# A change to a kernel

A Trainium2 kernel in raw Bass. Each change is traced through the code before it is run; then its result is given, and at the end why.

## The inputs

From the reference program:

~~~python
kernel_name = 'mk_gnn_preln_d2_gnn_r64_57b8d2'
~~~

The reference program's inputs, by name, type and shape:

~~~text
x: float32 [100000, 64]
src: int32 [25000]
dst: int32 [25000]
edge_attr_32: float32 [25000, 32]
L0_gnn_W_conv: float32 [64, 64]
L0_gnn_b_conv: float32 [64]
L0_gnn_W_res: float32 [64, 64]
L0_gnn_b_res: float32 [64]
L0_gnn_gamma: float32 [64]
L0_gnn_beta: float32 [64]
L1_gnn_W_m1: float32 [160, 80]
L1_gnn_b_m1: float32 [80]
L1_gnn_W_m2: float32 [80, 64]
L1_gnn_b_m2: float32 [64]
L1_gnn_W_c1: float32 [128, 96]
L1_gnn_b_c1: float32 [96]
L1_gnn_W_c2: float32 [96, 64]
L1_gnn_b_c2: float32 [64]
~~~

## The kernel

This version passes the check below. Parts that the changes do not touch are left out, as marked.

~~~python
from contextlib import ExitStack
import concourse.bass as bass
from concourse import mybir
F32 = mybir.dt.float32
BF16 = mybir.dt.bfloat16
I32 = mybir.dt.int32
ALU = mybir.AluOpType
ACT = mybir.ActivationFunctionType
AX = mybir.AxisListType.X
P = 128
D = 64
DE = 32
EJ = 4
EW = EJ * D
ER = 2 * EJ
EC = ER * D
EG = P * EJ
R = 16
RD = R * D
# ... lines 20 to 28 left out
XS = 6
CS = 3
RS = 4
MS = 8
class Stage:
    def __init__(self, sem, incs=1):
        self.sem, self.incs = sem, incs
    def after(self, step, k=None):
        return step * self.incs + (self.incs if k is None else k)
    def part(self, eng, step, k):
        if step >= 0:
            eng.wait_ge(self.sem, step * self.incs + k)
    def done(self, eng, step):
        self.part(eng, step, self.incs)
class Slots:
    def __init__(self, sems, incs=16):
        self.sems, self.incs = sems, incs
    def of(self, step):
        return self.sems[step % len(self.sems)]
    def after(self, step):
        return (step // len(self.sems) + 1) * self.incs
    def done(self, eng, step):
        if step >= 0:
            eng.wait_ge(self.of(step), self.after(step))
    def all_done(self, eng, steps):
# ... lines 54 to 62 stand in the diff
    assert PT * R + NS * STEP == N and PT <= P and NG == NS and PT * EJ + NG * EG == E
    assert N < 1 << 20 and NS % 2 == 0
    S = NS + 1
    G = NG + 1
    PAIRS = NS // 2 + 1
    H1, H2 = 80, 96
    with ExitStack() as ctx:
        def sb(name, shape, dt=F32):
            return ctx.enter_context(nc.sbuf_tensor(name, shape, dt))
        def pb(name):
            return ctx.enter_context(nc.psum_tensor(name, [P, 2 * HALF], F32))
        def sem(name):
            return ctx.enter_context(nc.semaphore(name))
        def stage(name, incs=1):
            return Stage(sem(name), incs)
        def slots(name, n, incs=16):
            return Slots([sem(f"{name}{q}") for q in range(n)], incs)
# ... lines 80 to 86 left out
        ident = sb("ident", [P, P])
# ... lines 88 to 90 left out
        ones16 = sb("ones16", [D + 1, P], BF16)
# ... lines 92 to 94 left out
        at = {}
        c0 = 0
        for name, n in PACKED:
            at[name] = packed[:, c0:c0 + n]
            c0 += n
# ... lines 100 to 106 stand in the diff
        bn = sb("bn", [P, 2, D])
        bn2 = sb("bn2", [P, 2])
        edge_idx = sb("edge_idx", [P, 2, G * EJ], I32)
        src_idx, dst_idx = edge_idx[:, 0, :], edge_idx[:, 1, :]
# ... lines 111 to 116 left out
        hT = sb("hT", [P, RD])
        rT = [sb(f"rT{q}", [P, RD]) for q in range(2)]
# ... lines 119 to 133 left out
        agg = sb("agg", [P, G * EW])
        xe = [sb(f"xe{q}", [P, EC]) for q in range(4)]
        ec = [sb(f"ec{q}", [P, EC]) for q in range(4)]
        esq = [sb(f"esq{q}", [P, EC]) for q in range(2)]
        rr = [sb(f"rr{q}", [P, EC]) for q in range(6)]
# ... lines 139 to 141 left out
        sums = [sb(f"sums{q}", [D + 1, EG]) for q in range(2)]
        heT = [sb(f"heT{q}", [P, EG]) for q in range(2)]
        inv = [sb(f"inv{q}", [P, EJ]) for q in range(2)]
        ragg = [sb(f"ragg{q}", [P, EW]) for q in range(2)]
        aggsq = [sb(f"aggsq{q}", [P, EW]) for q in range(2)]
        same = [sb(f"same{q}", [P, EG]) for q in range(2)]
# ... lines 148 to 163 stand in the diff
        bnw = heT[0][:, :].rearrange("p (i d) -> p i d", d=D)
        W = [pb(f"banks{i}") for i in range(4)]
        def bank(i):
            return W[i // 2][:, (i % 2) * HALF:(i % 2 + 1) * HALF]
# ... lines 168 to 173 left out
        s_c = sem("pool_constants")
        s_m = sem("vector_memsets")
        s_v = sem("vector_setup")
        s_b = sem("vector_bias_parts")
        s_put = sem("put_indices_ready")
# ... lines 179 to 184 stand in the diff
        A_ss = stage("squares_summed")
        A_inv = stage("deviations_inverted", NEWTON + 1)
# ... lines 187 to 221 left out
        B_rb = stage("r_normed")
# ... lines 223 to 225 left out
        B_ss = stage("x2_squares_summed")
# ... lines 227 to 230 left out
        B_ht = stage("h2T_copied", 2)
        B_c = stage("c_product", 2)
        B_cg = stage("c_gelu", 2)
        B_o = stage("out_product", 2)
        B_og = stage("out_gelu", 2)
# ... lines 236 to 253 stand in the diff
        C_g2 = stage("message2_gelu")
# ... lines 255 to 262 stand in the diff
        def dense_rows(a, s):
            if s < NS:
                return a[s * STEP:(s + 1) * STEP, :].rearrange("(p r) d -> p (r d)", r=R)
            return a[main:N, :].rearrange("(p r) d -> p (r d)", r=R)
        def nodes_of(s):
# ... lines 268 to 273 stand in the diff
            return 0 <= s < S
        def is_group(g):
            return 0 <= g < G
        def blocks(a, p):
            return a if p == P else a.rearrange("f (k n) -> f k n", n=P)[:, :, 0:p]
        def rows(a):
            return a.rearrange("p (r d) -> p r d", d=D)
        def side(a, k):
            return a.rearrange("p (j s d) -> p j s d", s=2, d=D)[:, :, k, :]
        def per_row(a, n=D):
            return a.unsqueeze(2).broadcast_to([a.shape[0], a.shape[1], n])
        def cols(a, w):
            return a.unsqueeze(1).broadcast_to([a.shape[0], w, a.shape[1]])
        def agg_of(g, p):
            return agg[0:p, g * EW:(g + 1) * EW]
# ... lines 289 to 292 left out
        def _(sp):
            def load_x(s):
                A_ctr.done(sp, s - XS)
                p = nodes_of(s)
                sp.dma_start(xt[s % XS][0:p, :], dense_rows(x, s)).then_inc(A_x.of(s), 16)
# ... lines 298 to 354 left out
            def store_edge_r(n):
# ... lines 356 to 358 left out
                sp.dma_start(edge_r[g][0:p, :], rr[n % 6][0:p, :]).then_inc(E_st.of(n), 16)
# ... lines 360 to 380 left out
            def load_rows(s):
                if s < XS:
                    sp.wait_ge(A_ctr.sem, A_ctr.after(S - 1))
                B_st.done(sp, s - XS)
                p = nodes_of(s)
                sp.dma_start(xt[s % XS][0:p, :], dense_rows(x, s)).then_inc(B_x.of(s), 16)
            def load_r(s):
                if s < 2:
                    sp.wait_ge(A_rsq.sem, A_rsq.after(S - 1))
# ... lines 390 to 392 left out
                sp.dma_start(blocks(rT[s % 2][:, :], p), blocks(r_rows[s], p)).then_inc(B_r.of(s), 16)
            def store_final(s):
                sp.wait_ge(B_fin.sem, B_fin.after(s))
# ... lines 396 to 402 stand in the diff
                    sp.wait_ge(E_stat.sem, E_stat.after(G - 1))
                p = edges_of(g)
                sp.dma_start(xe[g % 4][0:p, :], edge_x[g][0:p, :]).then_inc(C_ld.of(g), 16)
# ... lines 406 to 416 stand in the diff
                    sp.wait_ge(E_scan.sem, E_scan.after(G - 1))
                elif g < MS:
                    sp.wait_ge(B_rt.sem, B_rt.after(S - 1))
                    sp.wait_ge(B_t.sem, B_t.after(S - 1))
                    sp.wait_ge(B_y.sem, B_y.after(S - 1))
                load_same(mask[g % MS], prev_row, g, g, 0, P, C_sm)
            def stash_agg(g0, g1):
                for g in range(g0, g1):
                    p = edges_of(g)
                    sp.wait_ge(G_a.of(g), G_a.after(g))
                    sp.dma_start(edge_agg[g][0:p, :], agg_ring[g % RS][0:p, :]).then_inc(Y_st.of(g), 16)
# ... lines 428 to 434 left out
            for i in range(PAIRS + 1):
                a = 2 * i
                for s in (a + 2, a + 3):
                    if is_step(s):
                        load_r(s)
# ... lines 440 to 447 stand in the diff
                        store_final(s)
                    if i > 0 and is_step(s + XS):
                        load_rows(s + XS)
                due = min(G, max(stashed, 3 * (i - 16)))
                stash_agg(stashed, due)
                stashed = due
            for i in range(PAIRS + 1):
                a = 2 * i
                due = min(G, stashed + 3)
                stash_agg(stashed, due)
                stashed = due
                if i == 0:
# ... lines 460 to 466 stand in the diff
            C_put.all_done(sp, G)
        @block.gpsimd
        def _(pool):
            A = nc.gpsimd
            A.memset(ident[:, :], 0.0).then_inc(s_c, 1)
# ... lines 472 to 474 left out
            pool.wait_ge(s_c, 1)
            A.affine_select(out=ident[:, :], in_=ident[:, :], compare_op=ALU.not_equal, fill=1.0,
                            base=0, pattern=[[-1, P]], channel_multiplier=1).then_inc(s_c, 1)
# ... lines 478 to 487 left out
            def gather_x(n):
                g = group_of(n)
                p = edges_of(g)
# ... lines 491 to 503 stand in the diff
                    scatter(agg_rows, idx_of(put_first, g, j, p), agg_of(g, p)[:, j * D:(j + 1) * D], G_p.of(n))
            def gather_agg(g):
# ... lines 506 to 510 left out
            def put_final(g):
                p = edges_of(g)
                C_put.done(pool, g - 4)
                pool.wait_ge(C_fin.sem, C_fin.after(g))
# ... lines 515 to 522 left out
            pool.wait_ge(s_zero, 16 * S)
# ... lines 524 to 532 left out
        def _(dve):
# ... lines 534 to 544 left out
                def done(ins):
                    k[0] += 1
                    ins.then_inc(st.sem, 1)
                    st.part(dve, step, k[0])
# ... lines 549 to 593 left out
            def subtract_mean(tile, source, total, st, step, k):
                V.tensor_reduce(total, rows(source), AX, ALU.add).then_inc(st.sem, 1)
                st.part(dve, step, k)
                V.scalar_tensor_tensor(out=rows(tile), in0=per_row(total), scalar=-1.0 / D, in1=rows(source),
                                       op0=ALU.mult, op1=ALU.add).then_inc(st.sem, 1)
            def relu_scale(tile, source, deviation, st):
                V.scalar_tensor_tensor(out=tile, in0=source, scalar=0.0, in1=per_row(deviation), op0=ALU.max,
                                       op1=ALU.mult).then_inc(st.sem, 1)
            def dstat(i, s, p):
                return stat[0:p, i, (s % 2) * R:(s % 2 + 1) * R]
            def estat(i, g, p):
                return stat[0:p, i, 2 * R + (g % 2) * ER:2 * R + (g % 2 + 1) * ER]
            dve.wait_ge(s_m, 1)
            def center(s):
                p = nodes_of(s)
                dve.wait_ge(A_x.of(s), A_x.after(s))
# ... lines 610 to 612 left out
            for i in range(PAIRS):
# ... lines 614 to 622 left out
                for s in pair:
                    p = nodes_of(s)
                    t_ = rows(xc[s % CS][0:p, :])
# ... lines 626 to 628 left out
            def edge_center(n):
                p = edges_of(group_of(n))
                dve.wait_ge(E_x.of(n), E_x.after(n))
# ... lines 632 to 634 left out
            def edge_score(n):
                p = edges_of(group_of(n))
                t_ = ec[n % 4][0:p, :]
# ... lines 638 to 640 left out
                V.tensor_tensor(rows(prod[0:p, :]), side(t_, 0), side(t_, 1), ALU.mult).then_inc(E_sc.sem, 1)
                dve.wait_ge(E_sc.sem, E_sc.after(n, 1))
                E_exp.done(dve, n - 2)
                V.tensor_reduce(score[n % 2][0:p, :], rows(prod[0:p, :]), AX, ALU.add).then_inc(E_sc.sem, 1)
            def edge_weight(n):
# ... lines 646 to 652 stand in the diff
                dve.wait_ge(E_wt.sem, E_wt.after(n))
                dve.wait_ge(E_sm.of(n), E_sm.after(n))
# ... lines 655 to 657 left out
                V.tensor_tensor_scan(sums[n % 2][:, 0:c][:, ::-1], same[n % 2][0:D + 1, 0:c][:, ::-1],
                                     bank(4 + n % 2)[0:D + 1, 0:c][:, ::-1], carry,
                                     ALU.mult, ALU.add).then_inc(E_scan.sem, 1)
            def edge_finish(n):
# ... lines 662 to 667 left out
                here = rows(agg_of(g, p))
                V.reciprocal(i_, acc[:, :, D]).then_inc(E_f.sem, 1)
                dve.wait_ge(E_f.sem, E_f.after(n, 1))
                V.tensor_tensor(i_, i_, first[0:p, g * EJ:(g + 1) * EJ], ALU.mult).then_inc(E_f.sem, 1)
                dve.wait_ge(E_f.sem, E_f.after(n, 2))
# ... lines 673 to 679 stand in the diff
                for n in (a, b):
                    if is_group(n):
# ... lines 682 to 699 left out
            def link(ins):
                c[0] += 1
                ins.then_inc(s_bnd, 1)
                dve.wait_ge(s_bnd, c[0])
            dve.wait_ge(A_relu.sem, A_relu.after(S - 1))
            dve.wait_ge(A_rsq.sem, A_rsq.after(S - 1))
# ... lines 706 to 710 left out
            dve.wait_ge(E_stat.sem, E_stat.after(G - 1))
# ... lines 712 to 720 left out
            link(V.tensor_tensor(bn[:, 0, :], bn_in[:, 0, :], y_, ALU.mult))
            link(V.tensor_tensor(tmp, mean, bn[:, 0, :], ALU.mult))
            link(V.tensor_tensor(bn[:, 1, :], bn_in[:, 1, :], tmp, ALU.subtract))
            for k in range(2):
# ... lines 725 to 730 stand in the diff
                dve.wait_ge(B_x.of(s), B_x.after(s))
                dve.wait_ge(B_rt.sem, B_rt.after(s))
                V.tensor_tensor(here, W[0][0:p, :], here, ALU.add).then_inc(B_f.sem, 1)
# ... lines 734 to 738 left out
            def final_rows(s):
                p = nodes_of(s)
                here = xt[s % XS][0:p, :]
                dve.wait_ge(B_og.sem, B_og.after(s))
                dve.wait_ge(B_y.sem, B_y.after(s))
                V.tensor_tensor(here, here, gout[s % 2][0:p, :], ALU.add).then_inc(B_fin.sem, 1)
            def add_h2(s):
                p = nodes_of(s)
                here = xt[s % XS][0:p, :]
                dve.wait_ge(B_h.sem, B_h.after(s))
                V.tensor_tensor(here, here, xc[s % CS][0:p, :], ALU.add).then_inc(B_y.sem, 1)
            for i in range(PAIRS + 1):
# ... lines 751 to 763 left out
                for s in pair:
                    p = nodes_of(s)
                    t_ = rows(xc[s % CS][0:p, :])
                    relu_scale(t_, t_, dstat(3, s, p), B_h)
                if a in pair:
                    add_h2(a)
                if is_step(a - 1):
# ... lines 771 to 812 stand in the diff
                dve.wait_ge(C_sm.of(g), C_sm.after(g))
                C_c.done(dve, g - 4)
                C_ms.done(dve, g - 1)
                carry = pairT[(g - 1) % 4][D:P, EG - 1:EG] if g else 0.0
                V.tensor_tensor_scan(pairT[g % 4][D:P, 0:c_], mask[g % MS][D:P, 0:c_], m2T[g % 2][D:P, 0:c_], carry,
# ... lines 818 to 829 stand in the diff
                if is_group(a - 4):
# ... lines 831 to 843 stand in the diff
                    sum_squares(estat(1, g, p), esq[g % 2][0:p, :], C_sq, g, C_ss)
                if pair:
                    invert(i, P, 2 * R, 2 * R + ER * len(pair), C_inv, C_ss, pair[-1])
# ... lines 847 to 855 stand in the diff
            act.wait_ge(s_w, 16)
            def square(s, ready, summed, st):
# ... lines 858 to 860 left out
                A.activation(sq[s % 2][0:p, :], xc[s % CS][0:p, :], ACT.Square).then_inc(st.sem, 1)
            def copy_hT(s, ready, taken, st):
                p = nodes_of(s)
                for b in range(2):
# ... lines 865 to 868 left out
                    A.activation(blocks(hT[:, c], p), blocks(src_bank[:, c], p), ACT.Copy).then_inc(st.sem, 1)
# ... lines 870 to 901 left out
            def edge_square(n, p, ready, summed, st):
                ready.done(act, n)
                summed.done(act, n - 2)
                A.activation(esq[n % 2][0:p, :], ec[n % 4][0:p, :], ACT.Square).then_inc(st.sem, 1)
# ... lines 906 to 941 left out
            def norm_r(s):
# ... lines 943 to 948 left out
                A.activation(blocks(rb[s % 2][:, :], p), blocks(rT[s % 2][:, :], p), ACT.Identity,
                             bias=bn2[:, 1:2], scale=bn2[:, 0:1]).then_inc(B_rb.sem, 1)
# ... lines 951 to 957 left out
            def gelu_out(s, b):
# ... lines 959 to 962 left out
                A.activation(gout[s % 2][0:p, c], bank(6 + b)[0:p, :], ACT.Gelu).then_inc(B_og.sem, 1)
            def copy_h2T(s, b):
# ... lines 965 to 968 left out
                A.activation(blocks(hT[:, c], p), blocks(W[1][:, c], p), ACT.Copy).then_inc(B_ht.sem, 1)
# ... lines 970 to 972 left out
            for i in range(PAIRS + 1):
# ... lines 974 to 998 left out
                    gelu_out(q, 1)
                if is_step(b + 2):
# ... lines 1001 to 1015 stand in the diff
                C_m2.done(act, g - 2)
                A.activation(m1T[g % 2][0:H1, 0:c], bank(5)[0:H1, 0:c], ACT.Gelu, bias=bm1[:, :]).then_inc(C_g1.sem, 1)
            def edge_gelu2(g):
# ... lines 1019 to 1037 stand in the diff
                if is_group(p):
                    copy_edge(p)
                if is_group(u):
                    edge_gelu_c(u)
                if is_group(p):
# ... lines 1043 to 1064 stand in the diff
            pe.wait_ge(s_c, 2)
            pe.wait_ge(s_w, 16)
            b_res = bias16[:, 0, :, :].rearrange("p r d -> p (r d)")
            b_out = bias16[:, 1, :, :].rearrange("p r d -> p (r d)")
            def transpose_h(s, b, to, st):
                p = nodes_of(s)
                for i in range(4):
                    c = (4 * b + i) * P
                    ins = T.transpose(to[:, c:c + p], xc[s % CS][0:p, c:c + P], ident[0:p, 0:p])
                ins.then_inc(st.sem, 1)
# ... lines 1075 to 1089 left out
            def transpose_weighted(n):
# ... lines 1091 to 1093 left out
                for j in range(EJ):
                    ins = T.transpose(bank(4 + n % 2)[0:D + 1, j:p * EJ:EJ], weighted[n % 2][0:p, j, :],
                                      ident[0:p, 0:p])
                ins.then_inc(E_wt.sem, 1)
            def conv_product(n):
# ... lines 1099 to 1101 left out
                if n < 2:
                    pe.wait_ge(A_ht.sem, A_ht.after(S - 1))
                for j in range(EJ):
                    ins = T.matmul(bank(n % 2)[0:p, j * (D + 1):(j + 1) * (D + 1)], sums[n % 2][:, j:p * EJ:EJ],
                                   wconv[:, :], start=(j == 0), stop=(j == EJ - 1))
                ins.then_inc(E_acc.sem, 1)
            def transpose_edges(n):
# ... lines 1109 to 1111 left out
                for j in range(EJ):
                    ins = T.transpose(bank(6)[:, j * P:j * P + p], ec[n % 4][0:p, j * P:(j + 1) * P], ident[0:p, 0:p])
# ... lines 1114 to 1156 left out
            def transpose_r(s):
# ... lines 1158 to 1162 left out
                for k in range(K):
                    ins = T.transpose(W[0][0:p, k * P:(k + 1) * P], rb[s % 2][:, k * P:k * P + p], ident[:, :])
# ... lines 1165 to 1171 left out
            def c_product(s, b):
# ... lines 1173 to 1178 left out
                for i in range(2):
                    ins = T.matmul(blocks(bank(4 + i)[0:H2, :], p), wc1_node[i * D:i * D + D, :],
                                   blocks(hT[i * D:i * D + D, b * HALF:(b + 1) * HALF], p), start=True, stop=True)
                ins.then_inc(B_c.sem, 1)
            def out_product(s, b):
                p = nodes_of(s)
                to = bank(6 + b)
# ... lines 1186 to 1190 left out
                T.matmul(to[0:p, :], ones16[:, 0:p], b_out, start=False, stop=True).then_inc(B_o.sem, 1)
# ... lines 1192 to 1215 left out
            def fill_transpose(g):
                p = edges_of(g)
                C_fs.done(pe, g - 1)
                if g == 0:
                    pe.wait_ge(B_f.sem, B_f.after(S - 1, 1))
# ... lines 1221 to 1283 stand in the diff
                if is_group(p):
                    transpose_pair(p)
                if is_group(u):
                    edge_c(u)
                if is_group(p):
# ... lines 1289 to 1320 stand in the diff
    out = {name: np.zeros((P, n), np.float32) for name, n in PACKED}
    for h in (slice(0, D), slice(D, P)):
        out["wres2"][h, h] = a["L0_gnn_W_res"]
        out["wc1_node"][h, :] = a["L1_gnn_W_c1"][0:D]
        out["bres2"][h, 0] = a["L0_gnn_b_res"]
        out["bc2"][h, 0] = a["L1_gnn_b_c2"]
    out["wc1"][:, :] = a["L1_gnn_W_c1"]
    out["wm2"][0:80, D:P] = a["L1_gnn_W_m2"]
    out["wconv"][0:D, 0:D] = a["L0_gnn_W_conv"]
# ... lines 1330 to 1338 stand in the diff
    out["bn_in"][:, 0:D] = a["L0_gnn_gamma"]
    out["bn_in"][:, D:2 * D] = a["L0_gnn_beta"]
# ... lines 1341 to 1343 left out
    return np.concatenate([out[name] for name, _ in PACKED], axis=1)
def edge_layout(src, dst):
    import numpy as np
    E = len(src)
    G = -(-E // EG)
# ... lines 1349 to 1352 left out
    idx = np.zeros((P, 4, G, EJ), np.int32)
# ... lines 1354 to 1359 left out
_INS = ["x", "src", "dst", "edge_attr_32", "L0_gnn_W_conv", "L0_gnn_b_conv", "L0_gnn_W_res", "L0_gnn_b_res",
        "L0_gnn_gamma", "L0_gnn_beta", "L1_gnn_W_m1", "L1_gnn_b_m1", "L1_gnn_W_m2", "L1_gnn_b_m2",
        "L1_gnn_W_c1", "L1_gnn_b_c1", "L1_gnn_W_c2", "L1_gnn_b_c2"]
def kernel(**inputs):
    import numpy as np
# ... lines 1365 to 1371 stand in the diff
    for name, a in laid.items():
        a = np.ascontiguousarray(a)
# ... lines 1374 to 1379 left out
~~~

## The check

Each version is built for the chip and then run in the instruction-level simulator with its race detector on. The run must end, and the outputs must be finite and agree with the reference within bounds. A version can fail by a data race, a semaphore race, a deadlock, NaN or inf, wrong values, a read of memory that it has not written, or a refusal by the build. The simulator fills memory that was never written with NaN and refuses most reads of bytes that still belong to an earlier tile.

## Change 1, to the kernel above

~~~diff
--- before.py
+++ after.py
@@ -54,9 +54,9 @@
         for s in range(max(0, steps - len(self.sems)), steps):
             self.done(eng, s)
 def program(nc, t, out):
-    x, ea = t["x"], t["edge_attr_32"]
+    x, eaT = t["x"], t["edge_attr_t"]
     N = x.shape[0]
-    E = ea.shape[0]
+    E = eaT.shape[1]
     NS = N // STEP
     PT = (N - NS * STEP) // R
     NG = E // EG
@@ -100,7 +100,7 @@
         wres2, wc1_node, wc1, wm2 = at["wres2"], at["wc1_node"], at["wc1"], at["wm2"][0:H1, :]
         wconv = at["wconv"][0:D + 1, :]
         wc2 = at["wc2"][0:H2, :]
-        wm1_dst, wm1_rest = at["wm1_dst"][0:D, :], at["wm1_rest"][0:D + DE, :]
+        wm1, wm1_edge = at["wm1"], at["wm1_edge"]
         bres2, bm1, bm2, bc1, bc2 = at["bres2"], at["bm1"][0:H1, :], at["bm2"], at["bc1"][0:H2, :], at["bc2"]
         bn_in = at["bn_in"].rearrange("p (k d) -> p k d", k=2)
         bias_in = at["bias_in"][0:D + 1, :].rearrange("p (k d) -> p k d", k=2)
@@ -148,16 +148,15 @@
         mask = [same[0], same[1]] + [t_[:, q * EG:(q + 1) * EG] for t_ in (rb[0], rb[1], xc[0]) for q in range(2)]
         ga = [weighted[q][:, :, :].rearrange("p j d -> p (j d)")[:, 0:EW] for q in range(2)]
         ga += [prod, sb("ga3", [P, EW])]
-        hsrc = [sb(f"hsrc{q}", [P, EJ, D + DE]) for q in range(2)]
-        hdst = [ragg[q] for q in range(2)]
         fillT = sums
-        restT = [hT[:, q * EG:(q + 1) * EG] for q in range(2)]
+        fill_b = sb("fill_b", [D + 1, 2 * D])
+        attr = sb("attr", [P, EG])
         m1T, m2T = heT, rr[4:6]
         ecT = [rT[0][:, q * EG:(q + 1) * EG] for q in range(2)]
+        outT = [rT[1][:, q * EG:(q + 1) * EG] for q in range(2)]
         pairT = [sq[q // 2][:, (q % 2) * EG:(q % 2 + 1) * EG] for q in range(4)]
         x_ring = [sb(f"x_ring{q}", [P, EC]) for q in range(2)] + [gout[0][:, 0:EC], gout[0][:, EC:2 * EC]]
         agg_ring = [sb(f"agg_ring{q}", [P, EW]) for q in range(RS)]
-        eadd = aggsq
         bncol = sb("bncol", [P, 2])
         bnz = sb("bnz", [P, 2, D])
         bne = sb("bne", [P, 2, D])
@@ -179,6 +178,8 @@
         s_zero = sem("agg_rows_zeroed")
         s_bnd = sem("bn_vector")
         s_bnp = sem("bn_summed")
+        s_scaled = sem("agg_scaled")
+        s_fill = sem("fill_constants")
         A_x = slots("x_loaded", XS)
         A_ctr = stage("centered", 2)
         A_sq = stage("squared")
@@ -236,18 +237,20 @@
         B_fin = stage("final_row_ready")
         B_st = slots("final_rows_stored", XS)
         C_ld = slots("edge_rows_loaded", 4, 48)
-        C_ea = slots("edge_attr_loaded", 2)
+        C_ea = slots("edge_attr_loaded", 4)
         C_sm = slots("same_prev_loaded", MS)
         C_ft = stage("agg_transposed")
         C_fs = stage("agg_filled")
-        C_fb = stage("fill_transposed")
-        C_f = stage("edge_x2_centered", 7)
+        C_ra = stage("edge_r_scaled")
+        C_as = stage("edge_x2_summed")
+        C_xd = stage("dst_x2_copied")
+        C_f = stage("edge_x2_centered", 2)
         C_sq = stage("edge_x2_squared")
         C_ss = stage("edge_x2_squares_summed")
         C_inv = stage("edge_x2_deviations_inverted", NEWTON + 1)
-        C_h = stage("edge_h2_ready", 3)
-        C_t = stage("edge_h2_transposed", 2)
-        C_tc = stage("edge_h2T_copied", 2)
+        C_h = stage("edge_h2_ready", 2)
+        C_t = stage("edge_h2_transposed")
+        C_tc = stage("edge_h2T_copied")
         C_m1 = stage("message1_product")
         C_g1 = stage("message1_gelu")
         C_m2 = stage("message2_product")
@@ -255,8 +258,9 @@
         C_ms = stage("messages_summed")
         C_c = stage("edge_c_product")
         C_cg = stage("edge_c_gelu")
-        C_o = stage("edge_out_product")
-        C_og = stage("edge_out_gelu")
+        C_o = stage("pair_out_product")
+        C_og = stage("pair_out_gelu")
+        C_bt = stage("pair_out_transposed")
         C_fin = stage("dst_final_ready")
         C_put = slots("final_rows_scattered", 4, 16 * EJ)
         main = NS * STEP
@@ -268,6 +272,8 @@
             return P if s < NS else PT
         def edges_of(g):
             return P if g < NG else PT
+        def pair_shape(k):
+            return (P, EG) if 2 * k + 1 < G else (D, edges_of(2 * k) * EJ)
         def group_of(n):
             return G - 1 - n
         def is_step(s):
@@ -396,7 +402,7 @@
                 p = nodes_of(s)
                 sp.dma_start(dense_rows(out, s), xt[s % XS][0:p, :]).then_inc(B_st.of(s), 16)
             def load_edges(g):
-                C_h.done(sp, g - 4)
+                C_as.done(sp, g - 4)
                 sp.wait_ge(Y_st.of(g), Y_st.after(g))
                 if g < 4:
                     E_st.all_done(sp, G)
@@ -406,11 +412,10 @@
                 sp.dma_start(rr[g % 4][0:p, :], edge_r[g][0:p, :]).then_inc(C_ld.of(g), 16)
                 sp.dma_start(ga[g % 4][0:p, :], edge_agg[g][0:p, :]).then_inc(C_ld.of(g), 16)
             def load_attr(g):
-                C_t.part(sp, g - 2, 1)
-                p = edges_of(g)
-                sp.dma_start(hsrc[g % 2][0:p, :, D:D + DE],
-                             ea[g * EG:g * EG + p * EJ, :].rearrange("(p j) d -> p j d", j=EJ))\
-                  .then_inc(C_ea.of(g), 16)
+                C_m1.done(sp, g - 4)
+                c = edges_of(g) * EJ
+                q = (g % 4) * DE
+                sp.dma_start(attr[q:q + DE, 0:c], eaT[:, g * EG:g * EG + c]).then_inc(C_ea.of(g), 16)
             def load_prev(g):
                 C_ms.done(sp, g - MS)
                 if g < 2:
@@ -440,8 +445,8 @@
                 if i == PAIRS - 1:
                     for g in range(2):
                         load_prev(g)
+                    for g in range(4):
                         load_attr(g)
-                    for g in range(4):
                         load_edges(g)
                 for s in (a - 2, a - 1):
                     if is_step(s):
@@ -460,7 +465,7 @@
                     for g in range(2, 4):
                         load_prev(g)
                 for g, do in ((a + 4, load_prev), (a + 5, load_prev), (a + 4, load_edges), (a + 5, load_edges),
-                              (a + 2, load_attr), (a + 3, load_attr)):
+                              (a + 4, load_attr), (a + 5, load_attr)):
                     if is_group(g):
                         do(g)
             B_st.all_done(sp, S)
@@ -491,13 +496,14 @@
                 X_st.done(pool, n - RS)
                 waits_end()
                 for j in range(EJ):
-                    for k, idx in enumerate((src_idx, dst_idx)):
+                    for k, idx in enumerate((dst_idx, src_idx)):
                         c = (2 * j + k) * D
                         gather(x_ring[n % RS][0:p, c:c + D], x, idx_of(idx, g, j, p), G_x.of(n))
             def put_agg(n):
                 g = group_of(n)
                 p = edges_of(g)
                 G_p.done(pool, n - 4)
+                pool.wait_ge(s_scaled, 1 + (n + 7) // 8)
                 pool.wait_ge(E_f.sem, E_f.after(n, 3))
                 waits_end()
                 for j in range(EJ):
@@ -646,7 +652,7 @@
                 p = edges_of(group_of(n))
                 w = weighted[n % 2]
                 dve.wait_ge(E_exp.sem, E_exp.after(n))
-                V.tensor_tensor(w[0:p, :, 0:D], side(ec[n % 4][0:p, :], 0), per_row(w[0:p, :, D]), ALU.mult)\
+                V.tensor_tensor(w[0:p, :, 0:D], side(ec[n % 4][0:p, :], 1), per_row(w[0:p, :, D]), ALU.mult)\
                  .then_inc(E_w.sem, 1)
             def edge_scan(n):
                 c = edges_of(group_of(n)) * EJ
@@ -673,7 +679,7 @@
                 V.tensor_tensor(here, acc[:, :, 0:D], per_row(i_), ALU.mult).then_inc(E_f.sem, 1)
                 dve.wait_ge(E_f.sem, E_f.after(n, 3))
                 E_stat.done(dve, n - 2)
-                V.tensor_tensor(rows(ragg[n % 2][0:p, :]), here, side(rr[n % 6][0:p, :], 1), ALU.mult)\
+                V.tensor_tensor(rows(ragg[n % 2][0:p, :]), here, side(rr[n % 6][0:p, :], 0), ALU.mult)\
                  .then_inc(E_f.sem, 1)
             for i in range(PAIRS + 2):
                 a, b = 2 * i, 2 * i + 1
@@ -725,6 +731,20 @@
                 link(V.tensor_tensor(bnz[:, k, :], fold[:, :], bn[:, k, :], ALU.mult))
             link(V.tensor_reduce(bn2[:, :], bnz[:, :, :], AX, ALU.add))
             assert c[0] == BN_DONE
+            def scale_agg(p, g0, g1):
+                here = rows(agg[0:p, g0 * EW:g1 * EW])
+                V.tensor_tensor(here, here, cols(bn[0:p, 0, :], (g1 - g0) * EJ), ALU.mult).then_inc(s_scaled, 1)
+            scale_agg(edges_of(G - 1), G - 1, G)
+            scale_agg(P, G - 9, G - 1)
+            def setup_fill():
+                V.memset(fill_b[:, :], 0.0).then_inc(s_fill, 1)
+                for q in range(2):
+                    V.memset(sums[q][D:D + 1, :], 1.0).then_inc(s_fill, 1)
+                dve.wait_ge(s_c, 2)
+                dve.wait_ge(s_fill, 1)
+                V.tensor_copy(fill_b[0:D, 0:D], ident[0:D, 0:D]).then_inc(s_fill, 1)
+                for k in range(2):
+                    V.tensor_copy(fill_b[D:D + 1, k * D:(k + 1) * D], bn[D:D + 1, 1, :]).then_inc(s_fill, 1)
             def x2_center(s):
                 p = nodes_of(s)
                 here = xt[s % XS][0:p, :]
@@ -771,42 +791,38 @@
                     final_rows(a - 1)
                 if b in pair:
                     add_h2(b)
+                if i < 5:
+                    scale_agg(P, G - 17 - 8 * i, G - 9 - 8 * i)
+                if i == 6:
+                    setup_fill()
+            def scale_r(g):
+                p = edges_of(g)
+                here = rows(rr[g % 4][0:p, :])
+                dve.wait_ge(C_ld.of(g), C_ld.after(g))
+                V.tensor_tensor(here, here, cols(bn[0:p, 0, :], ER), ALU.mult).then_inc(C_ra.sem, 1)
             def fill_scan(g):
                 c_ = edges_of(g) * EJ
                 dve.wait_ge(C_ft.sem, C_ft.after(g))
                 dve.wait_ge(C_sm.of(g), C_sm.after(g))
-                C_fb.done(dve, g - 2)
+                C_as.done(dve, g - 2)
                 C_fs.done(dve, g - 1)
                 carry = fillT[1 - g % 2][0:D, EG - 1:EG] if g else 0.0
                 V.tensor_tensor_scan(fillT[g % 2][0:D, 0:c_], mask[g % MS][0:D, 0:c_], bank(0)[0:D, 0:c_], carry,
                                      ALU.mult, ALU.add).then_inc(C_fs.sem, 1)
             def edge_x2(g):
                 p = edges_of(g)
-                here = rr[g % 4][0:p, :]
-                dve.wait_ge(C_ld.of(g), C_ld.after(g))
-                dve.wait_ge(C_fb.sem, C_fb.after(g))
-                V.tensor_tensor(side(here, 1), side(here, 1),
-                                rows(bank(1)[0:p, (g % 2) * EW:(g % 2 + 1) * EW]), ALU.add).then_inc(C_f.sem, 1)
-                V.tensor_tensor(side(here, 0), side(here, 0), rows(ga[g % 4][0:p, :]), ALU.add).then_inc(C_f.sem, 1)
-                dve.wait_ge(C_f.sem, C_f.after(g, 2))
-                V.tensor_tensor(rows(here), rows(here), cols(bn[0:p, 0, :], ER), ALU.mult).then_inc(C_f.sem, 1)
-                dve.wait_ge(C_f.sem, C_f.after(g, 3))
-                V.tensor_tensor(here, here, xe[g % 4][0:p, :], ALU.add).then_inc(C_f.sem, 1)
-                dve.wait_ge(C_f.sem, C_f.after(g, 4))
-                V.tensor_tensor(rows(here), rows(here), cols(bn[0:p, 1, :], ER), ALU.add).then_inc(C_f.sem, 1)
-                dve.wait_ge(C_f.sem, C_f.after(g, 5))
+                dve.wait_ge(C_as.sem, C_as.after(g))
+                C_t.done(dve, g - 4)
                 C_h.done(dve, g - 4)
-                subtract_mean(ec[g % 4][0:p, :], here, estat(0, g, p), C_f, g, 6)
+                subtract_mean(ec[g % 4][0:p, :], bank(1 + g % 2)[0:p, :], estat(0, g, p), C_f, g, 1)
             def edge_h2(g):
                 p = edges_of(g)
-                mid = ec[g % 4][0:p, :]
-                dev = estat(3, g, p)
-                C_t.done(dve, g - 2)
-                relu_scale(hsrc[g % 2][0:p, :, 0:D], side(mid, 0), dev[:, 0:ER:2], C_h)
-                relu_scale(rows(hdst[g % 2][0:p, :]), side(mid, 1), dev[:, 1:ER:2], C_h)
-                dve.wait_ge(C_h.sem, C_h.after(g, 2))
-                V.tensor_tensor(rows(agg_of(g, p)), side(rr[g % 4][0:p, :], 1), rows(hdst[g % 2][0:p, :]), ALU.add)\
-                 .then_inc(C_h.sem, 1)
+                t_ = ec[g % 4][0:p, :]
+                relu_scale(rows(t_), rows(t_), estat(3, g, p), C_h)
+                dve.wait_ge(C_h.sem, C_h.after(g, 1))
+                dve.wait_ge(C_xd.sem, C_xd.after(g))
+                here = rows(agg_of(g, p))
+                V.tensor_tensor(here, here, side(t_, 0), ALU.add).then_inc(C_h.sem, 1)
             def message_scan(g):
                 c_ = edges_of(g) * EJ
                 dve.wait_ge(C_g2.sem, C_g2.after(g))
@@ -818,12 +834,14 @@
                                      ALU.mult, ALU.add).then_inc(C_ms.sem, 1)
             def edge_final(g):
                 p = edges_of(g)
-                here = agg_of(g, p)
-                dve.wait_ge(C_og.sem, C_og.after(g))
+                here = rows(agg_of(g, p))
+                dve.wait_ge(C_bt.sem, C_bt.after(g // 2))
                 dve.wait_ge(C_h.sem, C_h.after(g))
-                V.tensor_tensor(here, here, eadd[g % 2][0:p, :], ALU.add).then_inc(C_fin.sem, 1)
-            fill_scan(0)
-            fill_scan(1)
+                V.tensor_tensor(here, side(bank(7)[0:p, :], g % 2), here, ALU.add).then_inc(C_fin.sem, 1)
+            dve.wait_ge(s_fill, 6)
+            for g in range(2):
+                scale_r(g)
+                fill_scan(g)
             for i in range(PAIRS + 3):
                 a, b = 2 * i, 2 * i + 1
                 pair = [g for g in (a, b) if is_group(g)]
@@ -831,13 +849,16 @@
                     message_scan(a - 4)
                 if a in pair:
                     edge_x2(a)
-                if is_group(a - 5):
-                    edge_final(a - 5)
+                if is_group(a - 6):
+                    edge_final(a - 6)
                 if is_group(b - 4):
                     message_scan(b - 4)
                 if b in pair:
                     edge_x2(b)
+                if is_group(b - 6):
+                    edge_final(b - 6)
                 if is_group(a + 2):
+                    scale_r(a + 2)
                     fill_scan(a + 2)
                 for g in pair:
                     p = edges_of(g)
@@ -847,9 +868,8 @@
                 for g in pair:
                     edge_h2(g)
                 if is_group(b + 2):
+                    scale_r(b + 2)
                     fill_scan(b + 2)
-                if is_group(a - 4):
-                    edge_final(a - 4)
         @block.scalar
         def _(act):
             A = nc.scalar
@@ -1001,15 +1021,16 @@
                     norm_r(b + 2)
             def copy_edge(g):
                 c = edges_of(g) * EJ
-                act.wait_ge(C_t.sem, C_t.after(g, 1))
-                C_m1.done(act, g - 2)
-                if g < 2:
-                    act.wait_ge(B_c.sem, B_c.after(S - 1))
-                    act.wait_ge(B_ss.sem, B_ss.after(S - 1))
-                A.activation(restT[g % 2][0:D + DE, 0:c], bank(2)[0:D + DE, 0:c], ACT.Copy).then_inc(C_tc.sem, 1)
                 act.wait_ge(C_t.sem, C_t.after(g))
                 C_c.done(act, g - 4)
-                A.activation(pairT[g % 4][0:D, 0:c], bank(3)[0:D, 0:c], ACT.Copy).then_inc(C_tc.sem, 1)
+                C_ms.done(act, g - 3)
+                if g == 0:
+                    act.wait_ge(B_ss.sem, B_ss.after(S - 1))
+                A.activation(pairT[g % 4][:, 0:c], bank(3)[:, 0:c], ACT.Copy).then_inc(C_tc.sem, 1)
+            def copy_dst_x2(g):
+                p = edges_of(g)
+                act.wait_ge(C_as.sem, C_as.after(g))
+                A.activation(rows(agg_of(g, p)), side(bank(1 + g % 2)[0:p, :], 0), ACT.Copy).then_inc(C_xd.sem, 1)
             def edge_gelu1(g):
                 c = edges_of(g) * EJ
                 act.wait_ge(C_m1.sem, C_m1.after(g))
@@ -1019,19 +1040,22 @@
                 c = edges_of(g) * EJ
                 act.wait_ge(C_m2.sem, C_m2.after(g))
                 C_ms.done(act, g - 2)
-                A.activation(m2T[g % 2][D:P, 0:c], bank(7)[D:P, 0:c], ACT.Gelu, bias=bm2[D:P, :])\
+                A.activation(m2T[g % 2][D:P, 0:c], bank(0)[D:P, 0:c], ACT.Gelu, bias=bm2[D:P, :])\
                  .then_inc(C_g2.sem, 1)
             def edge_gelu_c(g):
                 c = edges_of(g) * EJ
                 act.wait_ge(C_c.sem, C_c.after(g))
-                C_o.done(act, g - 2)
+                C_o.done(act, g // 2 - 1)
+                if g == 0:
+                    act.wait_ge(B_rb.sem, B_rb.after(S - 1))
                 A.activation(ecT[g % 2][0:H2, 0:c], bank(4)[0:H2, 0:c], ACT.Gelu, bias=bc1[:, :])\
                  .then_inc(C_cg.sem, 1)
-            def edge_gelu_out(g):
-                p = edges_of(g)
-                act.wait_ge(C_o.sem, C_o.after(g))
-                C_fin.done(act, g - 2)
-                A.activation(eadd[g % 2][0:p, :], bank(6)[0:p, 0:EW], ACT.Gelu).then_inc(C_og.sem, 1)
+            def pair_gelu_out(k):
+                w, c = pair_shape(k)
+                act.wait_ge(C_o.sem, C_o.after(k))
+                C_bt.done(act, k - 2)
+                A.activation(outT[k % 2][0:w, 0:c], bank(6)[0:w, 0:c], ACT.Gelu, bias=bc2[0:w, :])\
+                 .then_inc(C_og.sem, 1)
             for i in range(PAIRS + 3):
                 a, b = 2 * i, 2 * i + 1
                 p, q, u, v = a - 2, a - 1, a - 4, a - 3
@@ -1043,22 +1067,22 @@
                     edge_gelu1(p)
                 if is_group(q):
                     copy_edge(q)
-                if is_group(u):
-                    edge_gelu_out(u)
+                if is_group(a):
+                    copy_dst_x2(a)
+                    edge_square(a, edges_of(a), C_f, C_ss, C_sq)
+                if is_group(v):
+                    edge_gelu_c(v)
                 if is_group(p):
                     edge_gelu2(p)
-                if is_group(a):
-                    edge_square(a, edges_of(a), C_f, C_ss, C_sq)
                 if is_group(q):
                     edge_gelu1(q)
-                if is_group(v):
-                    edge_gelu_c(v)
                 if is_group(b):
+                    copy_dst_x2(b)
                     edge_square(b, edges_of(b), C_f, C_ss, C_sq)
+                if is_group(u):
+                    pair_gelu_out(u // 2)
                 if is_group(q):
                     edge_gelu2(q)
-                if is_group(v):
-                    edge_gelu_out(v)
         @block.tensor
         def _(pe):
             T = nc.tensor
@@ -1221,63 +1245,81 @@
                 for j in range(EJ):
                     ins = T.transpose(bank(0)[0:D, j:p * EJ:EJ], agg_of(g, p)[:, j * D:(j + 1) * D], ident[0:p, 0:p])
                 ins.then_inc(C_ft.sem, 1)
-            def fill_back(g):
-                p = edges_of(g)
-                pe.wait_ge(C_fs.sem, C_fs.after(g))
-                C_f.part(pe, g - 1, 1)
-                c = (g % 2) * EW
-                for j in range(EJ):
-                    ins = T.transpose(bank(1)[0:p, c + j * D:c + (j + 1) * D], fillT[g % 2][0:D, j:p * EJ:EJ],
-                                      ident[0:D, 0:D])
-                ins.then_inc(C_fb.sem, 1)
-            def transpose_pair(g):
-                p = edges_of(g)
-                pe.wait_ge(C_h.sem, C_h.after(g, 1))
-                pe.wait_ge(C_ea.of(g), C_ea.after(g))
+            def sum_edges(g):
+                p = edges_of(g)
+                to = bank(1 + g % 2)[0:p, :]
+                C_f.done(pe, g - 2)
+                C_xd.done(pe, g - 2)
+                pe.wait_ge(C_ld.of(g), C_ld.after(g))
                 if g == 0:
                     pe.wait_ge(B_ht.sem, B_ht.after(S - 1))
+                    pe.wait_ge(s_fill, 6)
+                T.matmul(to, ident[0:p, 0:p], xe[g % 4][0:p, :], start=True, stop=False)
+                T.matmul(side(to, 1), ident[0:p, 0:p], rows(ga[g % 4][0:p, :]), start=False, stop=False)
+                pe.wait_ge(C_ra.sem, C_ra.after(g))
+                T.matmul(to, ident[0:p, 0:p], rr[g % 4][0:p, :], start=False, stop=False)
+                pe.wait_ge(C_fs.sem, C_fs.after(g))
+                for j in range(EJ):
+                    ins = T.matmul(to[:, j * P:(j + 1) * P], fillT[g % 2][0:D + 1, j:p * EJ:EJ], fill_b[:, :],
+                                   start=False, stop=(j == EJ - 1))
+                ins.then_inc(C_as.sem, 1)
+            def transpose_pair(g):
+                p = edges_of(g)
+                pe.wait_ge(C_h.sem, C_h.after(g, 1))
                 C_tc.done(pe, g - 1)
+                if g == 0:
+                    pe.wait_ge(B_ht.sem, B_ht.after(S - 1))
                 for j in range(EJ):
-                    ins = T.transpose(bank(2)[0:D + DE, j:p * EJ:EJ], hsrc[g % 2][0:p, j, :], ident[0:p, 0:p])
-                ins.then_inc(C_t.sem, 1)
-                pe.wait_ge(C_h.sem, C_h.after(g, 2))
-                for j in range(EJ):
-                    ins = T.transpose(bank(3)[0:D, j:p * EJ:EJ], hdst[g % 2][0:p, j * D:(j + 1) * D], ident[0:p, 0:p])
+                    ins = T.transpose(bank(3)[:, j:p * EJ:EJ], ec[g % 4][0:p, j * P:(j + 1) * P], ident[0:p, 0:p])
                 ins.then_inc(C_t.sem, 1)
             def message1(g):
                 c = edges_of(g) * EJ
-                pe.wait_ge(C_tc.sem, C_tc.after(g))
+                k = (g % 4) * DE
+                pe.wait_ge(C_ea.of(g), C_ea.after(g))
                 C_g1.done(pe, g - 1)
                 if g == 0:
                     pe.wait_ge(B_cg.sem, B_cg.after(S - 1))
-                T.matmul(bank(5)[0:H1, 0:c], wm1_rest[:, :], restT[g % 2][0:D + DE, 0:c], start=True, stop=False)
-                T.matmul(bank(5)[0:H1, 0:c], wm1_dst[:, :], pairT[g % 4][0:D, 0:c], start=False, stop=True)\
+                T.matmul(bank(5)[0:H1, 0:c], wm1_edge[k:k + DE, :], attr[k:k + DE, 0:c], start=True, stop=False)
+                pe.wait_ge(C_tc.sem, C_tc.after(g))
+                T.matmul(bank(5)[0:H1, 0:c], wm1[:, :], pairT[g % 4][:, 0:c], start=False, stop=True)\
                  .then_inc(C_m1.sem, 1)
             def message2(g):
                 c = edges_of(g) * EJ
                 pe.wait_ge(C_g1.sem, C_g1.after(g))
                 C_g2.done(pe, g - 1)
-                if g == 0:
-                    pe.wait_ge(B_og.sem, B_og.after(S - 1))
-                T.matmul(bank(7)[:, 0:c], wm2[:, :], m1T[g % 2][0:H1, 0:c], start=True, stop=True).then_inc(C_m2.sem, 1)
+                T.matmul(bank(0)[D:P, 0:c], wm2[:, D:P], m1T[g % 2][0:H1, 0:c], start=True, stop=True)\
+                 .then_inc(C_m2.sem, 1)
             def edge_c(g):
                 c = edges_of(g) * EJ
                 pe.wait_ge(C_ms.sem, C_ms.after(g))
                 C_cg.done(pe, g - 1)
                 T.matmul(bank(4)[0:H2, 0:c], wc1[:, :], pairT[g % 4][:, 0:c], start=True, stop=True)\
                  .then_inc(C_c.sem, 1)
-            def edge_out(g):
-                p = edges_of(g)
-                pe.wait_ge(C_cg.sem, C_cg.after(g))
-                C_og.done(pe, g - 1)
+            def pair_out(k):
+                C_og.done(pe, k - 1)
+                if k == 0:
+                    pe.wait_ge(B_og.sem, B_og.after(S - 1))
+                for g in range(2 * k, min(2 * k + 2, G)):
+                    c = edges_of(g) * EJ
+                    h = (g % 2) * D
+                    pe.wait_ge(C_cg.sem, C_cg.after(g))
+                    ins = T.matmul(bank(6)[h:h + D, 0:c], wc2[:, :], ecT[g % 2][0:H2, 0:c], start=True, stop=True)
+                ins.then_inc(C_o.sem, 1)
+            def pair_back(k):
+                w, c = pair_shape(k)
+                p = c // EJ
+                pe.wait_ge(C_og.sem, C_og.after(k))
+                C_fin.done(pe, 2 * k - 1)
+                if k == 0:
+                    pe.wait_ge(B_og.sem, B_og.after(S - 1))
                 for j in range(EJ):
-                    T.matmul(bank(6)[0:p, j * D:(j + 1) * D], ecT[g % 2][0:H2, j:p * EJ:EJ], wc2[:, :],
-                             start=(j == 0), stop=False)
-                T.matmul(bank(6)[0:p, 0:EW], ones16[:, 0:p], b_out[:, 0:EW], start=False, stop=True)\
-                 .then_inc(C_o.sem, 1)
+                    ins = T.transpose(bank(7)[0:p, j * P:j * P + w], outT[k % 2][0:w, j:c:EJ], ident[0:w, 0:w])
+                ins.then_inc(C_bt.sem, 1)
             fill_transpose(0)
-            fill_back(0)
+            sum_edges(0)
             fill_transpose(1)
+            sum_edges(1)
+            fill_transpose(2)
             for i in range(PAIRS + 3):
                 a, b = 2 * i, 2 * i + 1
                 p, q, u, v = a - 2, a - 1, a - 4, a - 3
@@ -1289,32 +1331,32 @@
                     message1(p)
                 if is_group(q):
                     transpose_pair(q)
-                if is_group(u):
-                    edge_out(u)
+                if is_group(v):
+                    edge_c(v)
                 if is_group(p):
                     message2(p)
-                if is_group(b):
-                    fill_back(b)
                 if is_group(q):
                     message1(q)
-                if is_group(v):
-                    edge_c(v)
+                if is_group(u):
+                    pair_out(u // 2)
                 if is_group(a + 2):
-                    fill_transpose(a + 2)
+                    sum_edges(a + 2)
+                if is_group(b + 2):
+                    fill_transpose(b + 2)
                 if is_group(q):
                     message2(q)
-                if is_group(v):
-                    edge_out(v)
-                if is_group(a + 2):
-                    fill_back(a + 2)
+                if is_group(u):
+                    pair_back(u // 2)
                 if is_group(b + 2):
-                    fill_transpose(b + 2)
+                    sum_edges(b + 2)
+                if is_group(a + 4):
+                    fill_transpose(a + 4)
 FP = 125
 FC = 200
 BN_PARTS = 4
 BN_DONE = 26
-PACKED = (("wres2", 128), ("wc1_node", 96), ("wc1", 96), ("wm2", 128), ("wconv", 65), ("wc2", 64), ("wm1_dst", 80),
-          ("wm1_rest", 80), ("bres2", 1), ("bm1", 1), ("bm2", 1), ("bc1", 1), ("bc2", 1), ("bn_in", 128),
+PACKED = (("wres2", 128), ("wc1_node", 96), ("wc1", 96), ("wm2", 128), ("wconv", 65), ("wc2", 64), ("wm1", 80),
+          ("wm1_edge", 80), ("bres2", 1), ("bm1", 1), ("bm2", 1), ("bc1", 1), ("bc2", 1), ("bn_in", 128),
           ("bias_in", 128))
 def packed_weights(a):
     import numpy as np
@@ -1330,9 +1372,10 @@
     out["wconv"][D, 0:D] = a["L0_gnn_b_conv"]
     out["wconv"][D, D] = 1.0
     out["wc2"][0:96, :] = a["L1_gnn_W_c2"]
-    out["wm1_dst"][0:D, :] = a["L1_gnn_W_m1"][D:2 * D]
-    out["wm1_rest"][0:D, :] = a["L1_gnn_W_m1"][0:D]
-    out["wm1_rest"][D:D + DE, :] = a["L1_gnn_W_m1"][2 * D:2 * D + DE]
+    out["wm1"][0:D, :] = a["L1_gnn_W_m1"][D:2 * D]
+    out["wm1"][D:P, :] = a["L1_gnn_W_m1"][0:D]
+    for q in range(0, P, DE):
+        out["wm1_edge"][q:q + DE, :] = a["L1_gnn_W_m1"][2 * D:2 * D + DE]
     out["bm1"][0:80, 0] = a["L1_gnn_b_m1"]
     out["bm2"][D:P, 0] = a["L1_gnn_b_m2"]
     out["bc1"][0:96, 0] = a["L1_gnn_b_c1"]
@@ -1365,7 +1408,7 @@
     import concourse.bacc as bacc
     from concourse.bass_utils import run_bass_kernel_spmd as run
     nc = bacc.Bacc("TRN2", target_bir_lowering=False, num_devices=1)
-    laid = {name: np.asarray(inputs[name]) for name in ("x", "edge_attr_32")}
+    laid = {"x": np.asarray(inputs["x"]), "edge_attr_t": np.asarray(inputs["edge_attr_32"]).T}
     laid["weights"] = packed_weights({name: np.asarray(inputs[name]) for name in _INS[4:]})
     laid["edge_idx"], laid["dst_windows"] = edge_layout(np.asarray(inputs["src"]), np.asarray(inputs["dst"]))
     arrays, aps = {}, {}
~~~

### Trace

1. Hunks in order.
- `eaT` replaces `ea`. `wm1`/`wm1_edge` replace the split weights.
- Tiles: `hsrc`, `hdst`, `restT` and `eadd` go; `fill_b`, `attr` and `outT` (over `rT[1]`) come.
- Semaphores `s_scaled`, `s_fill`, `C_ra`, `C_as`, `C_xd`, `C_bt` are added, `C_fb` goes, and counts of `C_f`, `C_h`, `C_t`, `C_tc` shrink.
- SP: `load_edges` waits `C_as`; `load_attr` has four quadrants.
- Pool: gathers go dst then src; `put_agg` waits `s_scaled`.
- DVE: `scale_agg`, `setup_fill`, `scale_r`, shorter `edge_x2` and `edge_h2`, and a changed `edge_final`.
- ACT: one `copy_edge`, `copy_dst_x2`, `pair_gelu_out`.
- PE: `sum_edges` in banks 1 and 2, `message2` in bank 0 upper, `pair_out` bank 6, `pair_back` bank 7.
- Host: weights repacked, attributes transposed.

2. Sizes. If `scale_agg` at i=4 starts at group 0, G-49=0, so G=49, PAIRS=25. `3 * (i - 16)` reaching 27 fits that. G=49 makes every slice exact. SBUF loses 3072 bytes of `hsrc` and gains 2560, so space shrinks. Seven more semaphores is small growth.

3. Side order. `enumerate((dst_idx, src_idx))` makes side 0 dst. `edge_weight` takes side 1 (src), `ragg` side 0 (dst), and the score multiplies both sides. `side(to, 1)` receives `ga` and `fill_b[0:D, 0:D]` puts the fill on side 0. Transposed, rows 0..63 are dst and 64..127 src, which meets `wm1[0:D]` = W_m1[D:2D]. The labels agree.

4. Scaling of agg. `1 + (n + 7) // 8`: n=0 needs 1 (group G-1); n=1..8 need 2 (G-2..G-9, the second call); n=9..16 need 3 (i=0); n=48 needs 7 = 2+5. Each threshold matches its call. Do the statistics see scaled data? `dve.wait_ge(E_stat.sem, E_stat.after(G - 1))` precedes. Could Pool stall before later `gather_x` calls that the BN needs? That loop is in omitted lines; the printed `s_zero` wait comes after the function definitions and nothing printed closes a cycle.

5. `setup_fill`: increments are one memset, two row memsets, one copy, two copies: six, which both `s_fill` waits use. `wait_ge(s_fill, 1)` puts the memset before the copies, `s_c` 2 covers `ident`. `fill_b[0:D, D:2D]` stays zero and row D holds the shift for both sides. Row D of `sums` is 1.0, and `fill_scan` writes only `[0:D]`.

6. `sum_edges`. First matmul start=True over 512 columns of the bank, all p partitions; the rest accumulate. The sum is xe + ga·s + r·s + fill·s + shift, with r scaled by `scale_r` before `C_ra`. Bank 1 at g=0 is free by `B_f(S-1,1)` in `fill_transpose(0)` and bank 2 by `B_ht`. Reuse waits `C_f` and `C_xd` of g-2, so both readers are done. `load_edges(g)` waits `C_as(g-4)`, the last reader of xe, ga and rr.

7. Readers of that bank: `edge_x2(g)` on DVE and `copy_dst_x2(g)` on ACT both wait `C_as(g)`. For g=1, ACT runs `copy_dst_x2(1)` after `edge_square(0)`, which starts at C_f of 0, while DVE is in `edge_x2(1)`. Nothing orders these two reads of bank 2. The Trainium skill's PSUM page says that even ScalarE-read with VectorE-read on one bank and quadrant collides on the chip. As a data conflict, though, neither access writes, so the values cannot differ by order. This is the open risk: it fails only if the detector counts read against read.

8. Bank 0 holds `fill_transpose` in partitions 0..63 and `message2` in 64..127. Those are different quadrants, which that page allows at once, and the cleared bits are per quadrant. `fill_transpose` waits `C_fs(g-1)`, `message2` waits `C_g2(g-1)`.

9. `message1`: K=32 operands start at 32·(g%4), both `wm1_edge` and `attr`, up to partition 96. The skill's TensorE page admits row starts 0/32/64/96. Attribute column p·4+j matches the transposed column order. `load_attr` waits `C_m1(g-4)`. For the last group 48·512+424 ends at E=25000 if PT=106.

10. pairT. `copy_edge(g)` overwrites all 128 rows, so the scan carry from slot g-4 must have been read: `C_ms.done(act, g - 3)`. `edge_c` is closed by `C_c(g-4)`; `message1` by `C_g2` before `message_scan` overwrites the src rows. At g=0 `B_ss` frees sq. The old hT wait left with `restT`.

11. Pair output. `pair_out(k)` fills rows 0..63 and 64..127 of bank 6; `outT[k%2]` waits `C_bt(k-2)`. rT's earlier reader is ACT, waited through `B_rb(S-1)` in `edge_gelu_c(0)`. `pair_back` writes `j*P:j*P+w`; `side(bank(7), g % 2)` picks the right half. Last pair k=24: w=64, g%2=0, p=PT; only written columns are read. `bc2` is packed in both halves.

12. `edge_h2`: relu in place on ec follows the square through `C_ss` and the inversion; the add waits `C_xd` and its own first step. The agg slot's earlier reader, `fill_transpose`, is before `C_as`. The scatter's completion before stashing lies in omitted lines.

13. Deadlock, trip i. PE: `edge_c(a-3)` needs `message_scan(b-4)`, which DVE reaches after `edge_x2(a)` and `edge_final(a-6)` (C_bt from trip i-1). `sum_edges(a+2)` needs `fill_scan(a+2)`, whose transpose came one trip earlier, and `copy_dst_x2(a)`, after ACT's `copy_edge(q)`, fed by earlier PE work. `pair_back` needs `edge_final(b-6)`, earlier in trip i. `fill_scan(b+2)` follows `edge_h2`, fed by ACT's square(b), after `message1(q)`, which PE has issued. SP issues `load_edges(a+4)` before `load_attr(a+4)`, whose `C_m1(a)` comes in trip i+1 without those loads. First trip: PE's prelude needs `fill_scan(0)` and `(1)`, both before DVE's loop. Last trip a=54 reaches `edge_final(48)`. No cycle closes.

14. Weighing: counts, layouts and lifetimes close. The riskiest new access is `copy_dst_x2` beside `edge_x2` on one bank, two reads, with writes closed by `C_f.done(pe, g - 2)` and `C_xd.done(pe, g - 2)`. A pass is forecast, with a bank conflict as the main alternative.

Verdict before the run: it passes the check (chance of passing: 64 in 100).

### Result

The version failed with a data race.

~~~text
PsumBankConflict: PSUM bank conflict (core 0): DVE READ(banks0) and the earlier Activation READ(banks0) both use PSUM bank 1, partitions 0-31, and nothing orders them: the earlier instruction is Activation instruction #1030 and engine DVE is only synchronized with Activation instructions through #1029.
Prior Instruction I-12631 : ACT Activation wait:S[edge_x2_summed]>=1 out=[dt.float32@agg_set:[[12544, 128], [1, 256]]] in=[dt.float32@banks0_set+512:[[1024, 128], [128, 4], [1, 64]], 0, 1, 0] func=ActivationFunctionType.Copy  update:S[dst_x2_copied]++1
Current Instruction I-7853 : DVE TensorReduce wait:S[edge_x2_summed]>=1 out=[dt.float32@stat_set+32:[[240, 128], [1, 8]]] in=[dt.float32@banks0_set+512:[[1024, 128], [64, 8], [1, 64]]] op=AluOpType.add axis=AxisListType.X  update:S[edge_x2_centered]++1
~~~

## Trying a fix

Step 7 named this fault: ACT #1030 is `copy_dst_x2(0)` and the DVE `TensorReduce` is the first half of `edge_x2(0)`. Both wait only `edge_x2_summed` >= 1, then read bank 1. ACT has to wait for both DVE reads.

~~~diff
--- before.py
+++ after.py
@@ -1031,4 +1031,5 @@
                 p = edges_of(g)
                 act.wait_ge(C_as.sem, C_as.after(g))
+                act.wait_ge(C_f.sem, C_f.after(g))
                 A.activation(rows(agg_of(g, p)), side(bank(1 + g % 2)[0:p, :], 0), ACT.Copy).then_inc(C_xd.sem, 1)
             def edge_gelu1(g):
~~~

`C_f.after(g)` counts both increments of `subtract_mean`, so both DVE reads precede the copy. `edge_x2(g)` never waits for `C_xd` of g, and `edge_square(g)`, next on ACT, already waits for the same count, so no cycle closes. PE still waits for both readers before refilling the bank. No tile or semaphore is added. A second fault that this early stop hid, in the scatter or the pair output, remains the main risk. Chance of passing: 77 in 100.

The patched version passed the check.

The run confirms that waiting for the count of both DVE reads closes the conflict, and the check found no later fault; the patched version was not run on a chip. The patch cures the fault and keeps the change whole. It gives up only the overlap of the ACT copy with those reads. The kept `C_as` wait is now redundant. Another place is a `C_xd` wait before the DVE reads, which no run tested.

## Why change 1 failed

The deciding rule comes from the check's message and the Trainium skill's PSUM page: two engines may not use one bank and quadrant unordered, even when both only read. A shared wait on the producer releases both readers and orders neither.

Before the change DVE was the only reader of bank 1 in this phase, and `C_f.part(pe, g - 1, 1)` held back PE's next write. `copy_dst_x2` brought in the second reader.

A chip would be harmed when the reads overlap: that page measured ScalarE-read with VectorE-read raising `PSUM_COLLISION`, with mostly wrong data. The overlap itself on this kernel is not run.

The trace in hindsight. Step 7 held the fault and let it go. It wrote "Nothing orders these two reads of bank 2" and cited the page's collision rule. It then assumed, without support, that "neither access writes, so the values cannot differ by order". The same page says colliding readers mostly get wrong data, so values can differ. The check's list names a data race and exempts no pair of reads, though it does not mention PSUM banks; the result shows that the detector reports a bank conflict under that name. The page's rule, with the equal `C_as.after(g)` waits, was reason enough to forecast a failure before the run.

Step 7 also worked g=1 through an interleaving, though g=0 shows the pair at once on bank 1, the one reported. Step 14 repeated the error by ranking two reads as a risk closed on the write side: `C_f.done(pe, g - 2)` and `C_xd.done(pe, g - 2)` only hold back the next PE write.

The other counts recheck: six `s_fill` increments, 3072 bytes freed against 2560 added, seven more semaphores.

To carry over. When a change gives a PSUM bank a second reader on another engine, check that a semaphore orders the two reads in each bank and quadrant; a shared wait on the producer does not, and two reads that overlap in time can still collide.
